# A change to a kernel

A Trainium2 kernel in Tile for eight cores. Each change is traced through the code before it is run; then its result is given, and at the end why.

## The inputs

From the reference program:

~~~python
kernel_name = 'mk_xattn_ffn_d1_seqx_r2_2a6144'
~~~

The reference program's inputs, by name, type and shape, before any split over the cores:

~~~text
x: bfloat16 [1, 4096, 512]
ctx_1024: bfloat16 [1, 3202, 512]
L0_xattn_Wk: bfloat16 [512, 512]
L0_xattn_Wv: bfloat16 [512, 512]
L0_xattn_bv: bfloat16 [512]
L0_xattn_Wq: bfloat16 [512, 512]
L0_xattn_bq: bfloat16 [512]
L0_xattn_Wo: bfloat16 [512, 512]
L0_xattn_bo: bfloat16 [512]
L0_ffn_w_router: bfloat16 [512, 16]
L0_ffn_w_fc: bfloat16 [16, 512, 256]
L0_ffn_w_gate: bfloat16 [16, 512, 256]
L0_ffn_w_proj: bfloat16 [16, 256, 512]
~~~

## The kernel

This version passes the check below.

~~~python
import numpy as np
import concourse.bass as bass
import concourse.tile as tile
from concourse import mybir
import ml_dtypes
F32 = mybir.dt.float32
BF = mybir.dt.bfloat16
F16 = mybir.dt.float16
I32 = mybir.dt.int32
U32 = mybir.dt.uint32
AF = mybir.ActivationFunctionType
OP = mybir.AluOpType
GRP = [list(range(8))]
EPS = 1e-5
NK = 3202
SCL = float(1.0 / np.sqrt(512.0))
def input_shard_spec():
    return {"x": (None, ("core_a", "core_b", "hbm"), None)}
def allgather(tc, every, mine, pattern):
    with tc.collective(replica_groups=GRP, shared_outs=[every], sems=1) as cc:
        (recv,) = cc.sems
        inc = cc.remote_dma_broadcast_einops(every, mine, remote_sem=recv, repeat=pattern)
        cc.wait_inc(recv, inc, acquire=[every])
def kernel(tc, ins, outs):
    nc = tc.nc
    g = lambda k: ins[k]
    x_d, ctx_d = g("x"), g("ctx_1024")
    Wk_d, Wq_d, Wv_d, Wo_d = [g("L0_xattn_" + n) for n in ("Wk", "Wq", "Wv", "Wo")]
    bq_d, bv_d, bo_d = [g("L0_xattn_" + n) for n in ("bq", "bv", "bo")]
    wr_d, wf_d, wg_d, wp_d = [g("L0_ffn_" + n) for n in ("w_router", "w_fc", "w_gate", "w_proj")]
    out_d = outs[0]
    idb_d = nc.inline_tensor(np.eye(128).astype(ml_dtypes.bfloat16), name="idb")
    ltri_d = nc.inline_tensor(np.triu(np.ones((128, 128)), 1).astype(ml_dtypes.bfloat16), name="ltri")
    pm = np.zeros((8, 8), np.float32)
    for i in range(8):
        pm[i, :i] = 1.0
    pm_d = nc.inline_tensor(pm, name="pmask")
    pid = nc.sync.partition_id()
    import contextlib
    es = contextlib.ExitStack()
    with es:
        pers = es.enter_context(tc.sbuf_pool(name="pers", bufs=1))
        psum = es.enter_context(tc.psum_pool(name="psum", bufs=1))
        def ps_mm():
            return psum.tile([128, 512], F32, name="mm", tag="mm", bufs=3)
        def ps_tp(shape, dt):
            return psum.tile(shape, dt, name="tp", tag="tp", bufs=2)
        def ps_acc():
            return psum.tile([128, 512], F32, name="acc", tag="acc", bufs=1)
        def ps_sm(n):
            return psum.tile([128, n], F32, name="sm", tag="sm", bufs=2)
        flip = [0]
        def evac(out, in_):
            flip[0] ^= 1
            if flip[0]:
                nc.vector.tensor_copy(out, in_)
            else:
                nc.scalar.activation(out, in_, AF.Copy)
        idb = pers.tile([128, 128], BF, name="idb_s")
        nc.scalar.dma_start(out=idb[:], in_=idb_d[:, :])
        idh = pers.tile([128, 128], F16, name="idh_s")
        ltri = pers.tile([128, 128], BF, name="ltri_s")
        ones = pers.tile([128, 128], BF, name="ones_s")
        pmask = pers.tile([128, 8], F32, name="pmask_s")
        iota16 = pers.tile([128, 16], F32, name="iota16")
        xT = pers.tile([128, 4, 512], BF, name="xT")
        xb = pers.tile([128, 4, 512], F32, name="xb")
        std = pers.tile([128, 4], F32, name="std")
        scl = pers.tile([128, 4], F32, name="scl")
        mhalf = pers.tile([128, 1], F32, name="mhalf")
        wr = pers.tile([128, 4, 16], BF, name="wr")
        xh = pers.tile([128, 4, 512], F16, name="xh")
        OH = pers.tile([128, 4, 32], BF, name="OH")
        p01 = pers.tile([128, 4, 2], F32, name="p01")
        kvs = contextlib.ExitStack()
        kv = kvs.enter_context(tc.sbuf_pool(name="kv", bufs=1, side="right"))
        K = kv.tile([128, 8, 5, 402], F16, name="K")
        V = kv.tile([128, 8, 3, 512], F16, name="V")
        Vr = kv.tile([128, 512], F16, name="Vr")
        Vl = kv.tile([2, 512], F16, name="Vl")
        with tc.sbuf_pool(name="st", bufs=1) as st:
            ctxs = st.tile([128, 3, 512], BF, name="ctxs")
            ctxe = st.tile([18, 512], BF, name="ctxe")
            nc.sync.dma_start(out=ctxs[:], in_=ctx_d[0, bass.ds(pid * 400, 384), :].rearrange("(t p) d -> p t d", p=128))
            nc.sync.dma_start(out=ctxe[:], in_=ctx_d[0, bass.ds(pid * 400 + 384, 18), :])
            x_s = st.tile([128, 4, 512], BF, name="x_s")
            W = {}
            for n, d, q in (("k", Wk_d, nc.scalar), ("q", Wq_d, nc.scalar), ("v", Wv_d, nc.gpsimd), ("o", Wo_d, nc.gpsimd)):
                W[n] = st.tile([128, 4, 512], BF, name="W" + n)
                q.dma_start(out=W[n][:], in_=d[:, :].rearrange("(t p) d -> p t d", p=128))
            bqv = st.tile([8, 128], BF, name="bqv")
            nc.sync.dma_start(out=bqv[0:4, :], in_=bq_d[:].rearrange("(t p) -> t p", p=128))
            nc.sync.dma_start(out=bqv[4:8, :], in_=bv_d[:].rearrange("(t p) -> t p", p=128))
            nc.sync.dma_start(out=x_s[:], in_=x_d[0, :, :].rearrange("(t p) d -> p t d", p=128))
            ctxr = st.tile([128, 512], BF, name="ctxr")
            rem_src = ctx_d[0, 0:3200, :].rearrange("(r k) d -> r k d", k=400)
            for r in range(8):
                nc.gpsimd.dma_start(out=ctxr[r * 16 : (r + 1) * 16, :], in_=rem_src[r, 384:400, :])
            ctxl = st.tile([2, 512], BF, name="ctxl")
            nc.gpsimd.dma_start(out=ctxl[:], in_=ctx_d[0, 3200:3202, :])
            bo_bc = st.tile([128, 512], BF, name="bo_bc")
            nc.sync.dma_start(out=bo_bc[:], in_=bo_d[:].rearrange("(o d) -> o d", o=1).broadcast_to([128, 512]))
            nc.sync.dma_start(out=pmask[:], in_=pm_d[bass.ds(pid, 1), :].broadcast_to([128, 8]))
            nc.sync.dma_start(out=ltri[:], in_=ltri_d[:, :])
            nc.sync.dma_start(out=wr[:], in_=wr_d[:, :].rearrange("(t p) e -> p t e", p=128))
            nc.vector.tensor_copy(idh[:], idb[:])
            nc.vector.memset(ones[:], 1.0)
            nc.vector.memset(mhalf[:], -0.5)
            nc.gpsimd.iota(iota16[:], [[1, 16]], base=0, channel_multiplier=0, allow_small_or_imprecise_dtypes=True)
            ctxT = st.tile([128, 4, 402], BF, name="ctxT")
            for dt in range(4):
                tp = ps_tp([128, 402], BF)
                for t in range(3):
                    nc.tensor.transpose(tp[:, t * 128 : (t + 1) * 128], ctxs[:, t, dt * 128 : (dt + 1) * 128], idb[:])
                nc.tensor.transpose(tp[:, 384:402], ctxe[:, dt * 128 : (dt + 1) * 128], idb[0:18, 0:18])
                evac(ctxT[:, dt, :], tp[:])
            bT = st.tile([128, 8], BF, name="bT")
            tp = ps_tp([128, 8], BF)
            nc.tensor.transpose(tp[:], bqv[:], idb[0:8, 0:8])
            nc.vector.tensor_copy(bT[:], tp[:])
            Mf = st.tile([128, 4, 512], F32, name="Mf")
            Mhi = st.tile([128, 4, 512], BF, name="Mhi")
            Mlo = st.tile([128, 4, 512], BF, name="Mlo")
            msum = st.tile([128, 4], F32, name="msum")
            mneg = st.tile([128, 4], F32, name="mneg")
            for dt in range(4):
                mm = ps_mm()
                for et in range(4):
                    nc.tensor.matmul(mm[:], W["k"][:, et, dt * 128 : (dt + 1) * 128], W["q"][:, et, :], start=et == 0, stop=et == 3)
                nc.scalar.activation(Mf[:, dt, :], mm[:], AF.Copy, accum_out=msum[:, dt : dt + 1])
                nc.vector.tensor_scalar(mneg[:, dt : dt + 1], msum[:, dt : dt + 1], -1.0 / 512, None, OP.mult)
                nc.vector.tensor_scalar(Mhi[:, dt, :], Mf[:, dt, :], mneg[:, dt : dt + 1], None, OP.add)
                nc.vector.scalar_tensor_tensor(Mlo[:, dt, :], Mf[:, dt, :], mneg[:, dt : dt + 1], Mhi[:, dt, :], OP.add, OP.subtract)
            us = ps_sm(4)
            for dt in range(4):
                for et in range(4):
                    nc.tensor.matmul(us[:, dt : dt + 1], W["k"][:, et, dt * 128 : (dt + 1) * 128], bT[:, et : et + 1], start=et == 0, stop=et == 3)
            uf = st.tile([128, 4], F32, name="uf")
            uh = st.tile([128, 4], BF, name="uh")
            ul = st.tile([128, 4], BF, name="ul")
            nc.vector.tensor_copy(uf[:], us[:])
            nc.vector.tensor_copy(uh[:], uf[:])
            nc.vector.tensor_tensor(ul[:], uf[:], uh[:], OP.subtract)
            urep = st.tile([128, 8, 128], BF, name="urep")
            nc.vector.tensor_copy(urep[:, 0:4, :], uh[:].unsqueeze(2).broadcast_to([128, 4, 128]))
            nc.vector.tensor_copy(urep[:, 4:8, :], ul[:].unsqueeze(2).broadcast_to([128, 4, 128]))
            mineK = st.tile([128, 5, 402], F16, name="mineK")
            for ct in range(4):
                mm = ps_mm()
                for i in range(8):
                    Mx = Mhi if i < 4 else Mlo
                    nc.tensor.matmul(mm[:, 0:402], Mx[:, i % 4, ct * 128 : (ct + 1) * 128], ctxT[:, i % 4, :], start=i == 0, stop=i == 7)
                evac(mineK[:, ct, :], mm[:, 0:402])
            mm = ps_mm()
            for i in range(8):
                nc.tensor.matmul(mm[:, 0:402], urep[:, i, :], ctxT[:, i % 4, :], start=i == 0, stop=i == 7)
            evac(mineK[:, 4, :], mm[:, 0:402])
            allgather(tc, K[:].rearrange("p r a k -> p r (a k)"), mineK[:].rearrange("p a k -> p (a k)"), "R p f -> S p R f")
            remT = st.tile([128, 4, 130], BF, name="remT")
            for dt in range(4):
                tp = ps_tp([128, 130], BF)
                nc.tensor.transpose(tp[:, 0:128], ctxr[:, dt * 128 : (dt + 1) * 128], idb[:])
                nc.tensor.transpose(tp[:, 128:130], ctxl[:, dt * 128 : (dt + 1) * 128], idb[0:2, 0:2])
                evac(remT[:, dt, :], tp[:])
            WoT = st.tile([128, 4, 512], BF, name="WoT")
            for et in range(4):
                tp = ps_tp([128, 512], BF)
                for o in range(4):
                    nc.tensor.transpose(tp[:, o * 128 : (o + 1) * 128], W["o"][:, o, et * 128 : (et + 1) * 128], idb[:])
                evac(WoT[:, et, :], tp[:])
            Vf = st.tile([128, 4, 512], F32, name="Vf")
            Vhi = st.tile([128, 4, 512], BF, name="Vhi")
            Vlo = st.tile([128, 4, 512], BF, name="Vlo")
            for dt in range(4):
                mm = ps_mm()
                for et in range(4):
                    nc.tensor.matmul(mm[:], W["v"][:, et, dt * 128 : (dt + 1) * 128], WoT[:, et, :], start=et == 0, stop=et == 3)
                nc.scalar.activation(Vf[:, dt, :], mm[:], AF.Copy)
                nc.vector.tensor_copy(Vhi[:, dt, :], Vf[:, dt, :])
                nc.vector.tensor_tensor(Vlo[:, dt, :], Vf[:, dt, :], Vhi[:, dt, :], OP.subtract)
            mineV = st.tile([128, 3, 512], F16, name="mineV")
            def v2(lhs, out, m):
                mm = ps_mm()
                for i in range(8):
                    nc.tensor.matmul(mm[0:m, :], lhs(i % 4), (Vhi if i < 4 else Vlo)[:, i % 4, :], start=i == 0, stop=i == 7)
                evac(out, mm[0:m, :])
            for t in range(3):
                v2(lambda d: ctxT[:, d, t * 128 : (t + 1) * 128], mineV[:, t, :], 128)
            allgather(tc, V[:].rearrange("p r a k -> p r (a k)"), mineV[:].rearrange("p a k -> p (a k)"), "R p f -> S p R f")
            v2(lambda d: remT[:, d, 0:128], Vr[:], 128)
            v2(lambda d: remT[:, d, 128:130], Vl[:], 2)
            for ct in range(4):
                tp = ps_tp([128, 512], BF)
                for t in range(4):
                    nc.tensor.transpose(tp[:, t * 128 : (t + 1) * 128], x_s[:, t, ct * 128 : (ct + 1) * 128], idb[:])
                evac(xT[:, ct, :], tp[:])
            bvrep = st.tile([128, 4, 128], BF, name="bvrep")
            nc.vector.tensor_copy(bvrep[:], bT[:, 4:8].unsqueeze(2).broadcast_to([128, 4, 128]))
            mm = ps_mm()
            for et in range(4):
                nc.tensor.matmul(mm[:], bvrep[:, et, :], WoT[:, et, :], start=et == 0, stop=et == 3)
            brow = st.tile([128, 512], F32, name="brow")
            nc.vector.tensor_tensor(brow[:], mm[:], bo_bc[:], OP.add)
            stt = st.tile([128, 4, 6], F32, name="stt")
            mv = st.tile([128, 4, 2], F32, name="mv")
            ve = st.tile([128, 4], F32, name="ve")
            for t in range(4):
                nc.gpsimd.tensor_tensor(xb[:, t, :], x_s[:, t, :], brow[:], OP.add)
                nc.vector.bn_stats(stt[:, t, :], x_s[:, t, :])
                nc.vector.bn_aggr(mv[:, t, :], stt[:, t, :])
            nc.vector.tensor_scalar(ve[:], mv[:, :, 1], EPS, None, OP.add)
            nc.scalar.activation(std[:], ve[:], AF.Sqrt)
            rstd = st.tile([128, 4], F32, name="rstd")
            nc.vector.reciprocal(rstd[:], std[:])
            nc.vector.tensor_scalar(scl[:], rstd[:], SCL, None, OP.mult)
        ew = es.enter_context(tc.sbuf_pool(name="ew", bufs=1))
        wf = ew.tile([128, 16, 4, 256], BF, name="wf")
        wg = ew.tile([128, 16, 4, 256], BF, name="wg")
        wp = ew.tile([128, 16, 2, 512], BF, name="wp")
        for e in range(16):
            nc.sync.dma_start(out=wg[:, e, :, :], in_=wg_d[e, :, :].rearrange("(t p) h -> p t h", p=128))
            nc.sync.dma_start(out=wf[:, e, :, :], in_=wf_d[e, :, :].rearrange("(t p) h -> p t h", p=128))
            nc.sync.dma_start(out=wp[:, e, :, :], in_=wp_d[e, :, :].rearrange("(t p) h -> p t h", p=128))
        with tc.sbuf_pool(name="at", bufs=1, side="right") as at:
            def t_(shape, dt, name, bufs=1):
                return at.tile(shape, dt, name=name, tag=name, bufs=bufs)
            for t in range(4):
                srow = t_([128, NK], F32, "srow")
                mx = t_([128, 8], F32, "mx", 2)
                for R in range(8):
                    w = 402 if R == 7 else 400
                    mm = ps_mm()
                    for ct in range(4):
                        nc.tensor.matmul(mm[:, 0:w], xT[:, ct, t * 128 : (t + 1) * 128], K[:, R, ct, 0:w], start=ct == 0, stop=ct == 3)
                    bs = t_([128, 402], F32, "bs", 2)
                    nc.scalar.activation(bs[:, 0:w], K[:, R, 4, 0:w], AF.Copy, scale=std[:, t : t + 1])
                    nc.vector.tensor_tensor_reduce(srow[:, R * 400 : R * 400 + w], mm[:, 0:w], bs[:, 0:w], 1.0, -3.0e38, OP.add, OP.max, mx[:, R : R + 1])
                nb = t_([128, 1], F32, "nb", 2)
                m1 = t_([128, 1], F32, "m1", 2)
                nc.vector.reduce_max(m1[:], mx[:], axis=mybir.AxisListType.X)
                nc.vector.tensor_scalar(nb[:], m1[:], scl[:, t : t + 1], -1.0, OP.mult, OP.mult)
                P = t_([128, NK], F16, "P")
                l = t_([128, 1], F32, "l", 2)
                nc.scalar.activation(P[:], srow[:], AF.Exp, bias=nb[:], scale=scl[:, t : t + 1], accum_out=l[:])
                rl = t_([128, 1], F32, "rl", 2)
                nc.vector.reciprocal(rl[:], l[:])
                blocks = [(P[:, R * 400 + i * 128 : R * 400 + (i + 1) * 128], V[:, R, i, :], 128) for R in range(8) for i in range(3)]
                Prem = t_([128, 128], F16, "Prem", 2)
                nc.vector.tensor_copy(Prem[:].rearrange("p (r k) -> p r k", k=16), P[:, 0:3200].rearrange("p (r k) -> p r k", k=400)[:, :, 384:400])
                blocks.append((Prem[:], Vr[:], 128))
                blocks.append((P[:, 3200:3202], Vl[:], 2))
                PT = t_([128, 26, 128], F16, "PT")
                acc = ps_acc()
                for b0 in range(0, 26, 8):
                    bl = blocks[b0 : b0 + 8]
                    tp = ps_tp([128, 8, 128], F16)
                    for j, (pa, _, m) in enumerate(bl):
                        nc.tensor.transpose(tp[0:m, j, :], pa, idh[:])
                    if len(bl) == 8:
                        evac(PT[:, b0 : b0 + 8, :], tp[:])
                    else:
                        nc.vector.tensor_copy(PT[:, 24, :], tp[:, 0, :])
                        nc.vector.tensor_copy(PT[0:2, 25, :], tp[0:2, 1, :])
                for b, (_, va, m) in enumerate(blocks):
                    nc.tensor.matmul(acc[:], PT[0:m, b, :], va, start=b == 0, stop=b == 25)
                x2 = xb[:, t, :]
                nc.vector.scalar_tensor_tensor(x2, acc[:], rl[:], x2, OP.mult, OP.add)
                s6 = t_([128, 6], F32, "s6", 2)
                mv2 = t_([128, 2], F32, "mv2", 2)
                v2e = t_([128, 1], F32, "v2e", 2)
                r2 = t_([128, 1], F32, "r2", 2)
                nc.vector.bn_stats(s6[:], x2)
                nc.vector.bn_aggr(mv2[:], s6[:])
                nc.gpsimd.tensor_scalar(v2e[:], mv2[:, 1:2], EPS, None, OP.add)
                nc.gpsimd.tensor_tensor(r2[:], v2e[:], mhalf[:], OP.pow)
                xn = t_([128, 512], F32, "xn")
                xl = t_([128, 512], F16, "xl")
                nc.vector.tensor_scalar(xn[:], x2, mv2[:, 0:1], r2[:], OP.subtract, OP.mult)
                nc.gpsimd.tensor_copy(xh[:, t, :], xn[:])
                nc.gpsimd.tensor_tensor(xl[:], xn[:], xh[:, t, :], OP.subtract)
                tp = ps_tp([128, 8, 128], F16)
                for i in range(8):
                    src = xh[:, t, i * 128 : (i + 1) * 128] if i < 4 else xl[:, (i - 4) * 128 : (i - 3) * 128]
                    nc.tensor.transpose(tp[:, i, :], src, idh[:])
                xhT = t_([128, 8, 128], F16, "xhT")
                evac(xhT[:], tp[:])
                lg = ps_sm(16)
                for i in range(8):
                    nc.tensor.matmul(lg[:], xhT[:, i, :], wr[:, i % 4, :], start=i == 0, stop=i == 7)
                lgs = t_([128, 16], F32, "lgs", 2)
                t8 = t_([128, 8], F32, "t8", 2)
                ix = t_([128, 8], U32, "ix", 2)
                ixf = t_([128, 8], F32, "ixf", 2)
                nm = t_([128, 1], F32, "nm", 2)
                e16 = t_([128, 16], F32, "e16", 2)
                z = t_([128, 1], F32, "z", 2)
                e2 = t_([128, 1], F32, "e2", 2)
                nc.vector.tensor_copy(lgs[:], lg[:])
                nc.vector.max(t8[:], lgs[:])
                nc.vector.max_index(ix[:], t8[:], lgs[:])
                nc.vector.tensor_copy(ixf[:], ix[:])
                nc.vector.tensor_scalar(nm[:], t8[:, 0:1], -1.0, None, OP.mult)
                nc.scalar.activation(e16[:], lgs[:], AF.Exp, bias=nm[:], accum_out=z[:])
                nc.scalar.activation(e2[:], t8[:, 1:2], AF.Exp, bias=nm[:])
                nc.vector.reciprocal(p01[:, t, 0:1], z[:])
                nc.vector.tensor_tensor(p01[:, t, 1:2], e2[:], p01[:, t, 0:1], OP.mult)
                for k in range(2):
                    nc.vector.tensor_scalar(OH[:, t, k * 16 : (k + 1) * 16], iota16[:], ixf[:, k : k + 1], None, OP.is_equal)
        kvs.close()
        mos = contextlib.ExitStack()
        mo = mos.enter_context(tc.sbuf_pool(name="mo", bufs=1, side="right"))
        iota = mo.tile([128, 1024], F16, name="iota")
        nc.gpsimd.iota(iota[:], [[1, 1024]], base=0, channel_multiplier=0, allow_small_or_imprecise_dtypes=True)
        def m_(shape, dt, name, bufs=1):
            return mo.tile(shape, dt, name=name, tag=name, bufs=bufs)
        cps = ps_sm(32)
        for t in range(4):
            nc.tensor.matmul(cps[:], ones[:], OH[:, t, :], start=t == 0, stop=t == 3)
        cnt = m_([128, 32], F32, "cnt")
        nc.vector.tensor_copy(cnt[:], cps[:])
        allc = m_([128, 8, 32], F32, "allc")
        allgather(tc, allc[:], cnt[:], "R p f -> S p R f")
        rank = m_([128, 4, 32], F32, "rank")
        for t in range(4):
            rp = ps_sm(32)
            for t2 in range(t):
                nc.tensor.matmul(rp[:], ones[:], OH[:, t2, :], start=t2 == 0, stop=False)
            nc.tensor.matmul(rp[:], ltri[:], OH[:, t, :], start=t == 0, stop=True)
            nc.vector.tensor_copy(rank[:, t, :], rp[:])
        n_e = m_([128, 16], F32, "n_e")
        inc = m_([128, 16], F32, "inc")
        lbase = m_([128, 32], F32, "lbase")
        zero16 = m_([128, 16], F32, "zero16")
        nc.vector.memset(zero16[:], 0.0)
        nc.vector.tensor_tensor(n_e[:], cnt[:, 0:16], cnt[:, 16:32], OP.add)
        nc.vector.tensor_tensor_scan(inc[:], n_e[:], zero16[:], 0.0, OP.add, OP.add)
        nc.vector.tensor_tensor(lbase[:, 0:16], inc[:], n_e[:], OP.subtract)
        nc.vector.tensor_tensor(lbase[:, 16:32], lbase[:, 0:16], cnt[:, 0:16], OP.add)
        offi = m_([1, 16], I32, "offi")
        nc.vector.tensor_copy(offi[:], lbase[0:1, 0:16])
        sl = m_([128, 4, 2], F32, "sl")
        tmp32 = m_([128, 32], F32, "tmp32")
        for t in range(4):
            nc.vector.tensor_tensor(tmp32[:], rank[:, t, :], lbase[:], OP.add)
            for k in range(2):
                ks = slice(k * 16, (k + 1) * 16)
                nc.vector.tensor_tensor_reduce(tmp32[:, ks], tmp32[:, ks], OH[:, t, ks], 1.0, 0.0, OP.mult, OP.add, sl[:, t, k : k + 1])
        S = [[m_([128, 1024], F16, f"S{t}{k}") for k in range(2)] for t in range(4)]
        Sd = m_([128, 4, 1024], F16, "Sd")
        for t in range(4):
            for k in range(2):
                nc.vector.tensor_scalar(S[t][k][:], iota[:], sl[:, t, k : k + 1], None, OP.is_equal)
            nc.vector.tensor_tensor(Sd[:, t, :], S[t][0][:], S[t][1][:], OP.add)
        Xg = m_([128, 4, 1536], BF, "Xg")
        oT = m_([128, 4, 1536], BF, "oT")
        nc.gpsimd.memset(Xg[:, :, 1024:1536], 0.0)
        for ch in range(2):
            for ct in range(4):
                mm = ps_mm()
                for t in range(4):
                    nc.tensor.matmul(mm[:], xh[:, t, ct * 128 : (ct + 1) * 128], Sd[:, t, ch * 512 : (ch + 1) * 512], start=t == 0, stop=t == 3)
                evac(Xg[:, ct, ch * 512 : (ch + 1) * 512], mm[:])
        for e in range(16):
            op_ = nc.tensor.value_load(offi[0:1, e : e + 1], min_val=0, max_val=1024)
            ov = nc.vector.value_load(offi[0:1, e : e + 1], min_val=0, max_val=1024)
            hT = m_([128, 2, 512], BF, "hT", 2)
            for ht in range(2):
                pg = ps_mm()
                for ct in range(4):
                    nc.tensor.matmul(pg[:], wg[:, e, ct, ht * 128 : (ht + 1) * 128], Xg[:, ct, bass.ds(op_, 512)], start=ct == 0, stop=ct == 3)
                pf = ps_mm()
                for ct in range(4):
                    nc.tensor.matmul(pf[:], wf[:, e, ct, ht * 128 : (ht + 1) * 128], Xg[:, ct, bass.ds(op_, 512)], start=ct == 0, stop=ct == 3)
                sg = m_([128, 512], BF, "sg", 2)
                nc.scalar.activation(sg[:], pg[:], AF.Silu)
                nc.vector.tensor_tensor(hT[:, ht, :], sg[:], pf[:], OP.mult)
            for et in range(4):
                po = ps_mm()
                for ht in range(2):
                    nc.tensor.matmul(po[:], wp[:, e, ht, et * 128 : (et + 1) * 128], hT[:, ht, :], start=ht == 0, stop=ht == 1)
                nc.vector.tensor_copy(oT[:, et, bass.ds(ov, 512)], po[:])
        base = m_([128, 32], F32, "base")
        tmpc = m_([128, 8, 32], F32, "tmpc")
        tot0 = m_([128, 16], F32, "tot0")
        nc.vector.tensor_tensor(tmpc[:], allc[:], pmask[:].unsqueeze(2).broadcast_to([128, 8, 32]), OP.mult)
        nc.vector.tensor_reduce(base[:], tmpc[:].rearrange("p r e -> p e r"), axis=mybir.AxisListType.X, op=OP.add)
        nc.vector.tensor_reduce(tot0[:], allc[:, :, 0:16].rearrange("p r e -> p e r"), axis=mybir.AxisListType.X, op=OP.add)
        nc.vector.tensor_tensor(base[:, 16:32], base[:, 16:32], tot0[:], OP.add)
        gp = m_([128, 4, 2], F32, "gp")
        for t in range(4):
            nc.vector.tensor_tensor(tmp32[:], rank[:, t, :], base[:], OP.add)
            for k in range(2):
                ks = slice(k * 16, (k + 1) * 16)
                nc.vector.tensor_tensor_reduce(tmp32[:, ks], tmp32[:, ks], OH[:, t, ks], 1.0, 0.0, OP.mult, OP.add, gp[:, t, k : k + 1])
        pk = m_([128, 4, 2], F32, "pk")
        pd = m_([128, 4, 2], F32, "pd")
        i511 = m_([128, 4, 2], F32, "i511")
        nc.vector.tensor_scalar(i511[:], gp[:], 511.0, None, OP.is_equal)
        nc.vector.tensor_scalar(pk[:], gp[:], 512.0, None, OP.is_lt)
        nc.vector.tensor_tensor(pk[:], pk[:], p01[:], OP.mult)
        nc.vector.tensor_tensor(pd[:], p01[:], pk[:], OP.subtract)
        D8 = m_([128, 4, 8, 16], BF, "D8")
        dtmp = m_([128, 16], F32, "dtmp")
        q511 = m_([128, 4, 32], BF, "q511")
        D8T = m_([128, 4, 128], BF, "D8T")
        PwT = m_([128, 4, 8, 128], BF, "PwT")
        tpd = ps_tp([128, 4, 128], BF)
        for t in range(4):
            nc.vector.tensor_scalar(dtmp[:], OH[:, t, 0:16], pd[:, t, 0:1], None, OP.mult)
            nc.vector.scalar_tensor_tensor(dtmp[:], OH[:, t, 16:32], pd[:, t, 1:2], dtmp[:], OP.mult, OP.add)
            nc.vector.tensor_copy(D8[:, t, :, :], dtmp[:].unsqueeze(1).broadcast_to([128, 8, 16]))
            for k in range(2):
                ks = slice(k * 16, (k + 1) * 16)
                nc.vector.tensor_scalar(q511[:, t, ks], OH[:, t, ks], i511[:, t, k : k + 1], None, OP.mult)
            nc.tensor.transpose(tpd[:, t, :], D8[:, t, :, :].rearrange("p r e -> p (r e)"), idb[:])
        evac(D8T[:], tpd[:])
        for t in range(4):
            Pw = m_([128, 1024], BF, "Pw", 2)
            Pw1 = m_([128, 1024], BF, "Pw1", 2)
            nc.vector.tensor_scalar(Pw[:], S[t][0][:], pk[:, t, 0:1], None, OP.mult)
            nc.vector.tensor_scalar(Pw1[:], S[t][1][:], pk[:, t, 1:2], None, OP.mult)
            nc.vector.tensor_tensor(Pw[:], Pw[:], Pw1[:], OP.add)
            tp = ps_tp([128, 8, 128], BF)
            for st_ in range(8):
                nc.tensor.transpose(tp[:, st_, :], Pw[:, st_ * 128 : (st_ + 1) * 128], idb[:])
            evac(PwT[:, t, :, :], tp[:])
        sel = m_([128, 8, 16], BF, "sel")
        for st_ in range(8):
            sp_ = ps_sm(16)
            for i in range(8):
                nc.tensor.matmul(sp_[:], S[i // 2][i % 2][:, st_ * 128 : (st_ + 1) * 128], q511[:, i // 2, (i % 2) * 16 : (i % 2) * 16 + 16], start=i == 0, stop=i == 7)
            nc.vector.tensor_copy(sel[:, st_, :], sp_[:])
        eo = m_([128, 8, 512], BF, "eo")
        for st_ in range(8):
            tp = ps_tp([128, 512], BF)
            for et in range(4):
                nc.tensor.transpose(tp[:, et * 128 : (et + 1) * 128], oT[:, et, st_ * 128 : (st_ + 1) * 128], idb[:])
            evac(eo[:, st_, :], tp[:])
        rps = ps_mm()
        for st_ in range(8):
            nc.tensor.matmul(rps[0:16, :], sel[:, st_, :], eo[:, st_, :], start=st_ == 0, stop=st_ == 7)
        Rm = m_([16, 512], BF, "Rm")
        nc.vector.tensor_copy(Rm[:], rps[0:16, :])
        Ra = m_([128, 512], BF, "Ra")
        allgather(tc, Ra[:], Rm[:], "R e f -> S (R e) f")
        for t in range(4):
            mm = ps_mm()
            for st_ in range(8):
                nc.tensor.matmul(mm[:], PwT[:, t, st_, :], eo[:, st_, :], start=st_ == 0, stop=False)
            nc.tensor.matmul(mm[:], D8T[:, t, :], Ra[:], start=False, stop=True)
            nc.vector.tensor_tensor(xT[:, t, :], mm[:], xb[:, t, :], OP.add)
        mos.close()
        fin = es.enter_context(tc.sbuf_pool(name="fin", bufs=1, side="right"))
        ally = fin.tile([128, 8, 2048], BF, name="ally")
        allgather(tc, ally[:], xT[:].rearrange("p t f -> p (t f)"), "R p f -> S p R f")
        for R in range(8):
            q = nc.sync if R % 2 else nc.scalar
            q.dma_start(out=out_d[0, R * 512 : (R + 1) * 512, :].rearrange("(t p) f -> p t f", p=128), in_=ally[:, R, :].rearrange("p (t f) -> p t f", t=4))
~~~

## The check

Each version is built for the chip and then run in the instruction-level simulator with its race detector on. The run must end, and the outputs must be finite and agree with the reference within bounds. A version can fail by a data race, a semaphore race, a deadlock, NaN or inf, wrong values, a read of memory that it has not written, or a refusal by the build. The simulator fills memory that was never written with NaN and refuses most reads of bytes that still belong to an earlier tile. Tile gives a tile its slot at its first write; tiles of one tag take their slots in the order in which the code first writes them, while other ready work may be reordered; a deadlock over slots is found when the kernel is built.

## Change 1, to the kernel above

~~~diff
--- before.py
+++ after.py
@@ -3,6 +3,7 @@
 import concourse.tile as tile
 from concourse import mybir
 import ml_dtypes
+from concourse.dve_ops import TENSOR_MUL_SAT, TENSOR_SCALAR_MUL_SAT
 F32 = mybir.dt.float32
 BF = mybir.dt.bfloat16
 F16 = mybir.dt.float16
@@ -13,6 +14,7 @@
 GRP = [list(range(8))]
 EPS = 1e-5
 NK = 3202
+BIG = 3.0e38
 SCL = float(1.0 / np.sqrt(512.0))
 def input_shard_spec():
     return {"x": (None, ("core_a", "core_b", "hbm"), None)}
@@ -40,7 +42,8 @@
     es = contextlib.ExitStack()
     with es:
         pers = es.enter_context(tc.sbuf_pool(name="pers", bufs=1))
-        psum = es.enter_context(tc.psum_pool(name="psum", bufs=1))
+        pst = contextlib.ExitStack()
+        psum = pst.enter_context(tc.psum_pool(name="psum", bufs=1))
         def ps_mm():
             return psum.tile([128, 512], F32, name="mm", tag="mm", bufs=3)
         def ps_tp(shape, dt):
@@ -336,8 +339,9 @@
         nc.vector.tensor_tensor_scan(inc[:], n_e[:], zero16[:], 0.0, OP.add, OP.add)
         nc.vector.tensor_tensor(lbase[:, 0:16], inc[:], n_e[:], OP.subtract)
         nc.vector.tensor_tensor(lbase[:, 16:32], lbase[:, 0:16], cnt[:, 0:16], OP.add)
-        offi = m_([1, 16], I32, "offi")
-        nc.vector.tensor_copy(offi[:], lbase[0:1, 0:16])
+        offi = m_([1, 16, 2], I32, "offi")
+        nc.vector.tensor_copy(offi[:, :, 0], lbase[0:1, 0:16])
+        nc.vector.tensor_scalar(offi[:, :, 1], n_e[0:1, :], 1.0, None, OP.max)
         sl = m_([128, 4, 2], F32, "sl")
         tmp32 = m_([128, 32], F32, "tmp32")
         for t in range(4):
@@ -351,7 +355,7 @@
             for k in range(2):
                 nc.vector.tensor_scalar(S[t][k][:], iota[:], sl[:, t, k : k + 1], None, OP.is_equal)
             nc.vector.tensor_tensor(Sd[:, t, :], S[t][0][:], S[t][1][:], OP.add)
-        Xg = m_([128, 4, 1536], BF, "Xg")
+        Xg = m_([128, 4, 1536], F16, "Xg")
         oT = m_([128, 4, 1536], BF, "oT")
         nc.gpsimd.memset(Xg[:, :, 1024:1536], 0.0)
         for ch in range(2):
@@ -360,25 +364,6 @@
                 for t in range(4):
                     nc.tensor.matmul(mm[:], xh[:, t, ct * 128 : (ct + 1) * 128], Sd[:, t, ch * 512 : (ch + 1) * 512], start=t == 0, stop=t == 3)
                 evac(Xg[:, ct, ch * 512 : (ch + 1) * 512], mm[:])
-        for e in range(16):
-            op_ = nc.tensor.value_load(offi[0:1, e : e + 1], min_val=0, max_val=1024)
-            ov = nc.vector.value_load(offi[0:1, e : e + 1], min_val=0, max_val=1024)
-            hT = m_([128, 2, 512], BF, "hT", 2)
-            for ht in range(2):
-                pg = ps_mm()
-                for ct in range(4):
-                    nc.tensor.matmul(pg[:], wg[:, e, ct, ht * 128 : (ht + 1) * 128], Xg[:, ct, bass.ds(op_, 512)], start=ct == 0, stop=ct == 3)
-                pf = ps_mm()
-                for ct in range(4):
-                    nc.tensor.matmul(pf[:], wf[:, e, ct, ht * 128 : (ht + 1) * 128], Xg[:, ct, bass.ds(op_, 512)], start=ct == 0, stop=ct == 3)
-                sg = m_([128, 512], BF, "sg", 2)
-                nc.scalar.activation(sg[:], pg[:], AF.Silu)
-                nc.vector.tensor_tensor(hT[:, ht, :], sg[:], pf[:], OP.mult)
-            for et in range(4):
-                po = ps_mm()
-                for ht in range(2):
-                    nc.tensor.matmul(po[:], wp[:, e, ht, et * 128 : (et + 1) * 128], hT[:, ht, :], start=ht == 0, stop=ht == 1)
-                nc.vector.tensor_copy(oT[:, et, bass.ds(ov, 512)], po[:])
         base = m_([128, 32], F32, "base")
         tmpc = m_([128, 8, 32], F32, "tmpc")
         tot0 = m_([128, 16], F32, "tot0")
@@ -430,6 +415,88 @@
             for i in range(8):
                 nc.tensor.matmul(sp_[:], S[i // 2][i % 2][:, st_ * 128 : (st_ + 1) * 128], q511[:, i // 2, (i % 2) * 16 : (i % 2) * 16 + 16], start=i == 0, stop=i == 7)
             nc.vector.tensor_copy(sel[:, st_, :], sp_[:])
+        pst.close()
+        hT = m_([128, 2, 2, 512], BF, "hT")
+        sg = m_([128, 2, 2, 512], BF, "sg")
+        Xe = m_([128, 2, 4, 512], F16, "Xe")
+        with tc.psum_pool(name="psf", bufs=1) as psf:
+            pgf = psf.tile([128, 4, 512], F32, name="pgf")
+            pout = psf.tile([128, 4, 512], F32, name="pout")
+            s_x, s_gf, s_sg, s_h, s_p, s_o = [tc.alloc_semaphore(n) for n in ("s_x", "s_gf", "s_sg", "s_h", "s_p", "s_o")]
+            done = {(s_x, 16): [Xg], (s_gf, 32): [Xe, wg, wf], (s_sg, 32): [], (s_h, 32): [pgf, sg],
+                    (s_p, 16): [hT, wp, offi], (s_o, 16): [pout, oT, offi]}
+            ET = mybir.EngineType
+            def regs(eng, e2):
+                _, v = nc.values_load_multi_w_load_instructions(offi[0:1, e2 * 2 : e2 * 2 + 2, :].rearrange("p e v -> p (e v)"), engines=(eng,), min_val=0, max_val=1024)
+                return v
+            with tc.tile_critical(name="ffn", done=done):
+                def proj(e):
+                    sr = nc.tensor.shape_register(e % 8)
+                    nc.tensor.wait_ge(s_h, 2 * e + 2)
+                    if e > 0:
+                        nc.tensor.wait_ge(s_o, e)
+                    for et in range(4):
+                        for ht in range(2):
+                            i = nc.tensor.matmul(pout[:, et, :].shape_from_register(sr), wp[:, e, ht, et * 128 : (et + 1) * 128], hT[:, e % 2, ht, :].shape_from_register(sr), start=ht == 0, stop=ht == 1)
+                    i.then_inc(s_p, 1)
+                for e in range(16):
+                    if e % 2 == 0:
+                        v = regs(ET.PE, e // 2)
+                    n = v[(e % 2) * 2 + 1]
+                    sr = nc.tensor.shape_register(e % 8)
+                    nc.tensor.move_shape([sr], [[(1, n), (1, 1), (1, 1), (1, 1)]])
+                    nc.tensor.wait_ge(s_x, e + 1)
+                    for ht in range(2):
+                        if e > 0:
+                            nc.tensor.wait_ge(s_h, 2 * (e - 1) + ht + 1)
+                        for gi, w in enumerate((wg, wf)):
+                            for ct in range(4):
+                                i = nc.tensor.matmul(pgf[:, ht * 2 + gi, :].shape_from_register(sr), w[:, e, ct, ht * 128 : (ht + 1) * 128], Xe[:, e % 2, ct, :].shape_from_register(sr), start=ct == 0, stop=ct == 3)
+                        i.then_inc(s_gf, 1)
+                    if e > 0:
+                        proj(e - 1)
+                proj(15)
+                for e in range(16):
+                    if e % 2 == 0:
+                        v = regs(ET.Activation, e // 2)
+                    n = v[(e % 2) * 2 + 1]
+                    s1 = nc.scalar.shape_register(e % 8)
+                    nc.scalar.move_shape([s1], [[(1, n), (1, 1), (1, 1), (1, 1)]])
+                    for ht in range(2):
+                        nc.scalar.wait_ge(s_gf, 2 * e + ht + 1)
+                        nc.scalar.activation(sg[:, e % 2, ht, :].shape_from_register(s1), pgf[:, ht * 2, :].shape_from_register(s1), AF.Silu).then_inc(s_sg, 1)
+                en = nc.vector
+                reg = {}
+                def load(e):
+                    if e % 2 == 0:
+                        v = regs(ET.DVE, e // 2)
+                        for j in range(2):
+                            reg[e + j] = (v[2 * j], v[2 * j + 1])
+                    off, n = reg[e]
+                    sr = [en.shape_register(4 * (e % 8) + j) for j in range(3)]
+                    en.move_shape(sr, [[(1, n), (1, 1), (1, 1), (1, 1)], [(1, n), (512, 4), (1, 1), (1, 1)], [(1, n), (1536, 4), (1, 1), (1, 1)]])
+                    return off, sr
+                info = {}
+                def xcopy(e):
+                    info[e] = load(e)
+                    off, sr = info[e]
+                    en.custom_op(TENSOR_SCALAR_MUL_SAT, out=Xe[:, e % 2, :, :].shape_from_register(sr[1]), in0=Xg[:, :, bass.ds(off, 512)].shape_from_register(sr[2]), s0=1.0, s1=1.0, imm2=BIG).then_inc(s_x, 1)
+                def place(e):
+                    off, sr = info[e]
+                    en.wait_ge(s_p, e + 1)
+                    en.custom_op(TENSOR_SCALAR_MUL_SAT, out=oT[:, :, bass.ds(off, 512)].shape_from_register(sr[2]), in0=pout[:, :, :].shape_from_register(sr[1]), s0=1.0, s1=1.0, imm2=BIG).then_inc(s_o, 1)
+                xcopy(0)
+                for e in range(16):
+                    if e < 15:
+                        xcopy(e + 1)
+                    sr = info[e][1]
+                    for ht in range(2):
+                        en.wait_ge(s_sg, 2 * e + ht + 1)
+                        en.custom_op(TENSOR_MUL_SAT, out=hT[:, e % 2, ht, :].shape_from_register(sr[0]), in0=sg[:, e % 2, ht, :].shape_from_register(sr[0]), in1=pgf[:, ht * 2 + 1, :].shape_from_register(sr[0]), s0=BIG, s1=-BIG).then_inc(s_h, 1)
+                    if e > 0:
+                        place(e - 1)
+                place(15)
+        psum = es.enter_context(tc.psum_pool(name="psum2", bufs=1))
         eo = m_([128, 8, 512], BF, "eo")
         for st_ in range(8):
             tp = ps_tp([128, 512], BF)
~~~

### Trace

1. Hunks in order.
 - Imports two custom VectorE ops and adds `BIG`.
 - `psum` moves from `es` to its own stack `pst`.
 - `offi` becomes `[1, 16, 2]`: offset and `max(n_e, 1)`.
 - `Xg` goes from BF to F16.
 - The automatic expert loop is removed, with tags `hT` (2 bufs) and `sg` (2 bufs).
 - After `sel`: `pst.close()`; new `hT`, `sg`, `Xe` in `mo`; pool `psf` with `pgf` and `pout`, four banks each; six semaphores; a critical section for TensorE, ScalarE and VectorE with lengths held in shape registers; then pool `psum2` rebinds `psum`.

2. PSUM space. The old pool holds mm 3 + tp 2 + acc 1 + sm 2 = 8 banks. `pgf` and `pout` are `[128, 4, 512]` F32, 8192 B each, together 16 KiB or 8 banks. The old pool closes first and `psum2` opens after `psf` leaves. `ps_mm` and `ps_tp` read `psum` from the enclosing function, so the rebinding reaches them; later tiles are `tp`, `rps` and `mm`. This fits.

3. Register values. `offi[...]` flattened for a pair gives off0, n0, off1, n1, so `v[(e % 2) * 2 + 1]` is the length and `v[2 * j]` the offset. A core has 512 tokens, each with two distinct experts, so n is at most 512; the offset is at most 1024, and 1024 + 512 = 1536 is the width of `Xg` and `oT`. Indices agree.

4. Does `oT` stay fully written? Lengths sum to 1024 and offsets are prefix sums, so columns 0..1023 are covered. An empty expert writes one column at the next expert's first slot, which that expert rewrites later; trailing empty experts hit column 1024, where `Xg` is the memset zero. The reader `oT[:, et, st_ * 128 ...]` stops at 1023. No unwritten read arises.

5. `Xe`, two slots. At e=0 VectorE does `xcopy(0)` and `xcopy(1)`. At e=1, `xcopy(2)` reuses slot 0. VectorE has already waited `s_sg >= 2`, met by ScalarE's second activation of expert 0, which waited `s_gf >= 2`, attached to TensorE's last read of that slot. Middle e=7: `xcopy(8)` follows `s_sg >= 14`, so expert 6's reads are over. Last: `xcopy(15)` at e=14 follows `s_sg >= 28`, expert 13 done.

6. `pgf`. TensorE at (e, ht) waits `s_h >= 2(e-1)+ht+1`, the multiply that read the same two banks; that multiply waited `s_sg`, so ScalarE's read is over too. ScalarE reads bank 2ht and VectorE bank 2ht+1 only after `s_gf`, attached to the last of eight matmuls. The Trainium skill states that matmuls complete in program order, so the increment covers all eight.

7. `pout`, `hT`, `sg`. `proj(e)` waits `s_o >= e`, thus `place(e-1)` is complete. `hT[e % 2]` was last read by `proj(e-2)`, covered by `place(e-2)` waiting `s_p >= e-1` in iteration e-1. `sg[e % 2]` at e=2: ScalarE follows `s_gf >= 5`, after TensorE's `s_h >= 3`, and VectorE's FIFO puts expert 0's multiplies before that. All covered.

8. Could the engines wait in a ring? TensorE: gf(0), then gf(1) needs `s_x >= 2`, given before VectorE's first `s_sg` wait, and `s_h >= 1`, which needs only gf(0). Then `proj(0)` needs `s_h >= 2`; VectorE's `place(0)` comes at e=1 after `s_h` 3 and 4, which need gf(1), already issued. Last: `proj(15)` needs `s_h >= 32` and `s_o >= 15`; `place(14)` precedes `place(15)`. Final values are 16, 32, 32, 32, 16, 16, equal to `done`. Each semaphore has one incrementing engine and one waiting engine.

9. Shape registers are reused after 8 experts; the waits above show expert e-4 complete by then. Steps 512 and 1536 match `Xe`/`pout` and `Xg`/`oT`. The multiply has one PSUM input, which is legal. The definitions of the custom ops are not printed, so nothing rests on them.

10. SBUF growth: `hT` stays 4096 B, `sg` goes 2048 to 4096, `Xe` adds 2·4·512·2 = 8192, `offi` adds 64. That is 10304 B, so a sum is needed for pools live together: `pers`, `ew`, `mo`.
 - `ew`: three weights of 32768 = 98304.
 - `pers`: four 256 B constants 1024, `xT` 4096, `xb` 8192, `xh` 4096, `OH` 256, `wr` 128, small ones 164 = 17956.

11. `mo` in bytes: `iota` 2048; `cnt`, `allc`, `rank`, `n_e`, `inc`, `lbase`, `zero16`, `offi`, `sl`, `tmp32` 2272; eight `S` 16384; `Sd` 8192; `Xg` 12288; `oT` 12288; `hT` 4096; `sg` 4096; `Xe` 8192; `base`, `tmpc`, `tot0` and four 32 B tiles 1344; `D8`, `dtmp`, `q511`, `D8T` 2368; `PwT` 8192; `Pw` and `Pw1`, two slots each, 8192; `sel` 256; `eo` 8192; `Rm` and `Ra` 2048. Sum 100448.

12. Total 98304 + 17956 + 100448 = 216708 B, about 211.6 KiB before any padding. The Trainium skill puts the usable part of a partition at about 208 KiB (212992 B) on trn2, after the 16 KiB descriptor scratch out of 224 KiB. The excess is 3716 B.

13. Does the passing code contradict that limit? Its `mo` phase is 216708 − 10304 = 206404 B. Its attention phase is `pers` 17956 + `ew` 98304 + `kv` (32160 + 24576 + 1024 + 1024 = 58784) + `at` about 35364 = 210408 B, also below 212992. Both fit, so the limit stands unrefuted.

14. Can a dead tile lend its bytes? Every `m_` tile has its own tag, and without `offset=` slots are shared only within a tag; `Xe`, `S`, `PwT` and `eo` sit in one open pool. `ew` stays open to the end on `es`, and `mos.close()` comes after all of them. Nothing printed frees 3716 B.

15. Weighing. The semaphore protocol closes everywhere traced; no race, ring or unwritten read was found. The space total passes the usable partition size on any schedule and would be met at build, before any run. The remaining doubt is the exact size of the limit the builder applies. The forecast is a refusal for lack of SBUF space.

Verdict before the run: the build refuses it (chance of passing: 29 in 100).

### Result

The version was refused by the build.

~~~text
AssertionError: this matmul with shape_from_register operands is refused. Verified on hardware, with 128 partitions in rhs and in out at tile_position (0, 0): bf16 without a perf_mode; fp8 DoubleRow / DoubleRowSwInterleave without is_transpose. Got perf_mode=None, rhs dtype float16, 128 partitions in rhs and 128 in out at (0, 0), is_transpose=false on TRN2
~~~

## Trying a fix

The message refuses a matmul whose operands use `shape_from_register`. Its line names what is verified without a perf_mode: bf16 with 128 partitions in rhs and out at tile_position (0, 0). Of the values it got, perf_mode=None, the 128 partitions and (0, 0) agree with that; rhs dtype float16 does not. The rhs in float16 is `Xe[:, e % 2, ct, :]`, since the change declares `Xe = m_([128, 2, 4, 512], F16, "Xe")`. The only other such matmul, in `proj`, reads `hT`, which is BF. The repair has to give the gate and up matmuls a BF moving operand. `Xe` is that operand. `Xg` now feeds only the VectorE copy, so its F16 may stay: it holds gathered `xh` values, and the copy into a BF `Xe` rounds them once, as the old BF `Xg` did.

~~~diff
--- before.py
+++ after.py
@@ -419,5 +419,5 @@
         hT = m_([128, 2, 2, 512], BF, "hT")
         sg = m_([128, 2, 2, 512], BF, "sg")
-        Xe = m_([128, 2, 4, 512], F16, "Xe")
+        Xe = m_([128, 2, 4, 512], BF, "Xe")
         with tc.psum_pool(name="psf", bufs=1) as psf:
             pgf = psf.tile([128, 4, 512], F32, name="pgf")
~~~

Both register-shaped matmuls then read BF on 128 partitions, so this refusal goes. Shapes, bytes and semaphores stay as traced. The copy now converts F16 to BF; the placing copy already converts F32 to BF with the same op. What remains is what the first refusal may have hidden: the ScalarE and VectorE parts of the critical section are built after it, and the space total of 216708 B stands above about 208 KiB. That keeps the odds moderate. Chance of passing: 56 in 100.

The patched version was refused by the build.

~~~text
ValueError: Not enough space for pool "mo" with 98.09375 kb per partition, max_allocated=0 in MemoryType.SB. There was 94.25 kb per partition left
Pool allocated at kernel.py:314
~~~

### A second try, on top of the first

The first try's cause held: the float16 refusal is gone, and the space fault it hid now shows. The message says that pool "mo" needs 98.09375 kb, which is 100448 B, the sum of step 11, while 94.25 kb, 96512 B, are left. So `mo` is 3936 B too large. The change set it off by adding `Xe` with 8192 B, 2048 B in `sg` and 64 B in `offi`. A repair has to free at least 3936 B. `Pw` and `Pw1` each hold two slots of 2048 B, and all their uses end before the expert section. One slot each frees 4096 B and leaves 96352 B, 94.09375 kb. The two slots of `Xe`, `hT` and `sg`, on which the semaphore counts rest, stay as they are.

~~~diff
--- before.py
+++ after.py
@@ -401,6 +401,6 @@
         evac(D8T[:], tpd[:])
         for t in range(4):
-            Pw = m_([128, 1024], BF, "Pw", 2)
-            Pw1 = m_([128, 1024], BF, "Pw1", 2)
+            Pw = m_([128, 1024], BF, "Pw")
+            Pw1 = m_([128, 1024], BF, "Pw1")
             nc.vector.tensor_scalar(Pw[:], S[t][0][:], pk[:, t, 0:1], None, OP.mult)
             nc.vector.tensor_scalar(Pw1[:], S[t][1][:], pk[:, t, 1:2], None, OP.mult)
~~~

`mo` then asks for 96352 B against 96512 B, a margin of 160 B. With one slot, the next `Pw` write waits for the eight transposes of the previous round, and the next `Pw1` write for its add; neither waits for anything later, so no ring forms. The message's total equals the plain sum, so no padding upsets the count. The remaining doubt is the simulated run of the critical section, whose waits were traced as closed. Chance of passing: 80 in 100.

The patched version passed the check.

The run confirms both patches together: BF `Xe` meets the operand rule, and one slot each for `Pw` and `Pw1` brings `mo` within its space. Together they cure the two faults for the check; the patched version was not run on a chip. They give up the F16 of `Xe` and the overlap that the second `Pw` and `Pw1` slots allowed. `hT`, the other register-shaped moving operand, needed no mend.

## Why change 1 failed

Two rules decide, and both come from the builder's messages. A register-shaped matmul has to be of a verified form, and a pool has to fit whole in the bytes that the open pools leave. Before the change the expert matmuls had static shapes of 512 with only a register offset, and `mo` took 100448 − 10304 = 90144 B beside the same `pers` and `ew`, so neither rule was broken.

On a chip. The build refuses this version, so no program exists and nothing reaches a chip.

The trace in hindsight. The forecast of a refusal was right, but its cause was not the first message. Step 1 recorded `Xg` going to F16, yet no step took up the dtype of the register-shaped operands; step 9 covered steps, PSUM inputs and register reuse.

The predicted "refusal for lack of SBUF space" was a real second fault, hidden by the dtype refusal, and the first try's run showed it. The sum of step 11 matches that message to the byte. The excess of step 12, 3716 B, was 220 B short of the real 3936 B: the builder left `mo` 96512 B, where 212992 − 98304 − 17956 gives 96732 B. The printed lines do not account for the difference.

One clause of step 6 is false: the multiply did not read "the same two banks". It reads only `pgf[:, ht * 2 + 1]`, and ScalarE reads the other bank. The order that the step draws still holds, because the multiply waited on `s_sg`. The patched version leaves the semaphore code of steps 5 to 8 as it was, and it passed the race detector.

To carry over. When a matmul's operands gain `shape_from_register`, check the moving operand's dtype, perf mode, partitions and tile position against the verified set, bf16 without a perf mode here, before working through space or semaphores. Then finish the space sum all the same, since the first refusal can hide a second.
